# A change to a kernel

A Trainium2 kernel in raw Bass. Each change is traced through the code before it is run; then its result is given, and at the end why.

## The inputs

From the reference program:

~~~python
kernel_name = 'mk_adaln_d1_jaxref_r4_297c4b'
~~~

The reference program's inputs, by name, type and shape:

~~~text
L0_attn_hidden_states: float32 [2, 2048, 256]
L0_attn_ln_gamma: float32 [256]
L0_attn_ln_beta: float32 [256]
L0_attn_W_qkv: float32 [768, 256]
L0_attn_b_qkv: float32 [768]
L0_attn_W_out: float32 [256, 256]
L0_attn_b_out: float32 [256]
L0_ffn_gate_w: float32 [8, 256]
L0_ffn_gate_b: float32 [8]
L0_ffn_w1: float32 [8, 256, 256]
L0_ffn_b1: float32 [8, 256]
L0_ffn_w2: float32 [8, 256, 256]
L0_ffn_b2: float32 [8, 256]
L0_ffn_w3: float32 [8, 256, 256]
L0_ffn_b3: float32 [8, 256]
L0_c: float32 [2, 256]
L0_wmod: float32 [256, 1536]
~~~

## The kernel

This version passes the check below. Parts that the changes do not touch are left out, as marked.

~~~python
import concourse.bass as bass
from concourse import mybir
from contextlib import ExitStack
P = 128
B, S, H = 2, 2048, 256
HEADS, HD = 16, 16
EXPERTS = 8
EPS = 1e-5
FLOOR = 0.25
KC = H // P
CHUNK = 512
CHUNKS = S // CHUNK
TILES = CHUNK // P
STILES = S // P
HEADROWS = B * HEADS
PARTS = 3
TERMS = 6
TROWS = TERMS * HD
HEAD_DMAS = 2 * TERMS
VW = 32
C_COND, C_BQK, C_LNG, C_LNB = 0, 4, 8, 10
C_EB = 12
C_IOTA = 44
NCOLS = 52
R_BV, R_BO, R_GB = 0, H, 2 * H
NROWS = 2 * H + EXPERTS
SA, CA, GA, SB_, CB, GB = range(6)
M_CA, M_SA, M_GA, M_GB = range(4)
def build(nc, x, cols, rows, wmod, wqkv_t, wout_t, gate_t, w1, w2, w3, b3, ident, ident_b, out):
    f32, f32r, bf16, u32 = mybir.dt.float32, mybir.dt.float32r, mybir.dt.bfloat16, mybir.dt.uint32
    ALU, ACT, AX = mybir.AluOpType, mybir.ActivationFunctionType, mybir.AxisListType
    ds = bass.ds
    ctx = ExitStack()
    def sb(name, shape, dt=f32):
        return ctx.enter_context(nc.sbuf_tensor(name, shape, dt))
    def sem(name):
        return ctx.enter_context(nc.semaphore(name))
    with ctx:
        q_parts = nc.dram_tensor("q_parts", [PARTS, HEADROWS * HD, S], bf16, kind="Internal").ap()
        k_parts = nc.dram_tensor("k_parts", [PARTS, HEADROWS * HD, S], bf16, kind="Internal").ap()
# ... lines 41 to 58 left out
        at = [0]
        def piece(n):
            at[0] += n
            return small[:, at[0] - n:at[0]]
        stats2 = piece(B * TILES * 6).rearrange("p (t n) -> p t n", n=6)
        mv2 = piece(B * TILES * 2).rearrange("p (t n) -> p t n", n=2)
# ... lines 65 to 74 left out
        free_at_first = piece(3)
        ctx_sum = [piece(TILES * (HD + 1)).rearrange("p (t n) -> p t n", t=TILES) for _ in range(2)]
        rec = [piece(4) for _ in range(B)]
        logits = sb("logits", [P, STILES, B, EXPERTS])
        mparts = [sb(f"mparts{n}", [P, PARTS, TILES], bf16) for n in range(2)]
        mrows = [sb(f"mrows{n}", [PARTS * TILES, P], bf16) for n in range(2)]
        b3g = sb("b3g", [P, B, H])
        early = ExitStack()
        def sb_early(name, shape, dt=f32):
            return early.enter_context(nc.sbuf_tensor(name, shape, dt))
        vall = sb_early("vall", [P, HEADROWS * STILES * HD])
        pall = sb_early("pall", [P, STILES * CHUNK])
        q6 = sb_early("q6", [P, 2, S], bf16)
        k6 = sb_early("k6", [P, 2, S], bf16)
        vs = sb_early("vs", [P, 2, STILES, VW])
        acc_sb = sb_early("acc_sb", [P, 2, CHUNK])
        xr = sb_early("xr", [P, B, H])
# ... lines 92 to 94 left out
        def sb_late(name, shape, dt=f32):
            return late.enter_context(nc.sbuf_tensor(name, shape, dt))
# ... lines 97 to 100 left out
        with nc.sbuf_tensor("call", [P, HEADROWS * STILES * HD], f32) as call:
# ... lines 102 to 104 left out
        late.close()
        v_heads = vall[:, :].rearrange("p (g t d) -> p g t d", t=STILES, d=HD)
        ctx_q = call[:, :].rearrange("p (n d) -> p n d", d=HD)
        ctx_h = call[:, :].rearrange("p (b h t d) -> p b h t d", b=B, h=HEADS, d=HD)
        s1 = call[:, :].rearrange("p (u b n) -> p u b n", u=4, b=B)
        h_tile = s1[:, 0].rearrange("p b (t f) -> p b t f", f=H)
# ... lines 111 to 118 left out
        t3v = t3[:, :].rearrange("p (u n) -> p u n", u=4)
        k6f = k6[:, :, :].bitcast(f32)
        wqkv = t3[:, 2 * TILES * H:2 * TILES * H + KC * 3 * H].rearrange("p (k n) -> p k n", k=KC)
        c_tile = [k6f[:, b].rearrange("p (t f) -> p t f", f=H) for b in range(B)]
        z_tile = [t3v[:, b].rearrange("p (t f) -> p t f", f=H) for b in range(B)]
        hc_t = ctx_t = [t3v[:, 2 + b].rearrange("p (k s) -> p k s", k=KC) for b in range(B)]
        cwt = [t3v[:, 2 + n, 0:CHUNK] for n in range(2)]
        h_full = t3v[:, 0].rearrange("p (n s) -> p n s", n=2)
        cond_b = t3v[:, 0, 0:KC * B * P].rearrange("p (k b n) -> p k b n", k=KC, b=B)
        gtmp = t3v[:, 1].rearrange("p (a n) -> p a n", a=2)
        GATES = STILES * B * EXPERTS
        gate_wide = [call[:, n * GATES:(n + 1) * GATES].rearrange("p (t e) -> p t e", e=EXPERTS) for n in range(4)]
        gate_slim = [call[:, 4 * GATES + n * STILES * B:4 * GATES + (n + 1) * STILES * B] for n in range(4)]
        gate_p = logits[:, :, :, :].rearrange("p t b e -> p (t b) e")
        gate_w = cw[:, :, :, :].rearrange("p t b e -> p (t b) e")
        GATE_PARTS = [slice(0, (CHUNKS - 1) * TILES * B), slice((CHUNKS - 1) * TILES * B, STILES * B)]
        w3g = gah[:, 0, :, :]
        ps = ctx.enter_context(nc.psum_tensor("ps", [P, 8, CHUNK], f32))
        TB = (0, 6)
        MISC, ACC = 7, 6
        RING = [0, 1, 2, 0, 1, 2, 0, 1, 0, 2, 1, 0, 2, 1, 0, 2]
        BACK = [next(d for d in range(1, 17) if RING[u - d] == RING[u]) for u in range(16)]
        SCORE, ST = 0, 3
        acc_ps = ps[:, ACC, :]
        ctx_ps = ps[:, MISC, :].rearrange("p (t g n) -> p t g n", t=TILES, g=4)
        mt_ps = ps[0:PARTS * TILES, MISC, 0:P // 2].bitcast(bf16)
        cols_in = sem("cols_in")
        const_in = sem("const_in")
        x_in = [sem(f"x_in{n}") for n in range(2)]
        wmod_in = [sem(f"wmod_in{n}") for n in range(2)]
        sig_done = sem("sig_done")
        cond_done = sem("cond_done")
        ca_mm = sem("ca_mm")
        mod_mm = sem("mod_mm")
        gates_done = sem("gates_done")
        fixed_done = sem("fixed_done")
        dve_step = sem("dve_step")
        pool_step = sem("pool_step")
        var_ready = sem("var_ready")
        std_ready = sem("std_ready")
        ln1_done = sem("ln1_done")
        h_ready = sem("h_ready")
        h_first = sem("h_first")
        xr_step = sem("xr_step")
        xr_done = sem("xr_done")
        rest_ready = sem("rest_ready")
        rest_own = sem("rest_own")
        ca_ready = sem("ca_ready")
        ga_copied = sem("ga_copied")
        nmr_ready = sem("nmr_ready")
        y_ready = sem("y_ready")
        xt_mm = sem("xt_mm")
        xn_ready = sem("xn_ready")
        qk_mm = sem("qk_mm")
        v_mm = sem("v_mm")
        part1_ready = sem("part1_ready")
        parts_ready = sem("parts_ready")
        v_ready = sem("v_ready")
        parts_out = [sem(f"parts_out{b}") for b in range(B)]
        head_in = [sem(f"head_in{s}") for s in range(2)]
        v_staged = sem("v_staged")
        scores_mm = sem("scores_mm")
        max_done = sem("max_done")
        top_done = sem("top_done")
        m_parts = sem("m_parts")
        mt_mm = sem("mt_mm")
        mt_copied = sem("mt_copied")
# ... lines 186 to 193 left out
        ctx_done = sem("ctx_done")
        c_copied = sem("c_copied")
        ct_mm = sem("ct_mm")
        ct_ready = sem("ct_ready")
        proj_mm = sem("proj_mm")
        proj_read = sem("proj_read")
        z_ready = sem("z_ready")
        ht_mm = sem("ht_mm")
        ht_ready = sem("ht_ready")
        gate_mm = sem("gate_mm")
        gl_read = sem("gl_read")
        logits_less = sem("logits_less")
        gate_exp = sem("gate_exp")
# ... lines 207 to 224 left out
        CONSTS = 7 * 16
        STEPS = HEADROWS * CHUNKS
        QUADS = STILES // 4
        OPS = 4 * TILES
        FLAT = EXPERTS * CHUNKS
        def wait_apart(eng, semaphore, value):
            eng.wait_ge(semaphore, value)
            eng.nop(nofuse=True)
        def on_two(ap, n):
            return ap.unsqueeze(1).to_broadcast([P, n, ap.shape[1]])
        block = ctx.enter_context(nc.Block())
        @block.sync
        def _(sp):
# ... lines 238 to 255 left out
            def store_parts(c, b):
                sp.wait_ge(parts_ready, c * (4 * B) + 4 * (b + 1))
                for o in range(4):
                    row = (b * KC + o % KC) * P
                    dst = (q_parts, k_parts)[o // KC][:, row:row + P, ds(c * CHUNK, CHUNK)]
                    sp.dma_start(dst.rearrange("r p s -> p r s"), parts[:, b, o]).then_inc(parts_out[b], 16)
# ... lines 262 to 264 left out
            def load_head(g, s):
                for term, (qr, kr) in enumerate(((0, 0), (0, 1), (0, 2), (1, 0), (1, 1), (2, 0))):
                    for dst, src, r in ((q6, q_parts, qr), (k6, k_parts, kr)):
                        sp.dma_start(dst[term * HD:(term + 1) * HD, s, :],
                                     src[r, ds(g * HD, HD), :]).then_inc(head_in[s], 16)
            def load_m(n, par, s, c):
                sp.wait_ge(mt_copied, n + 1)
                for r in range(PARTS):
                    sp.dma_start(q6[TROWS + r:TROWS + r + 1, s, c * CHUNK:(c + 1) * CHUNK],
                                 mrows[par][r * TILES:(r + 1) * TILES, :]).then_inc(m_in[par], 16)
# ... lines 275 to 280 left out
            def steps(i, first, last):
                for s in range(2):
                    if not (last and s == 1):
                        if not (first and s == 0):
                            sp.wait_ge(st_mm, (i * 2 + s) * (CHUNKS * STILES))
                        load_head(i * 2 + (s + 1), 1 - s)
                    for c in range(CHUNKS):
                        if last and s == 1 and c == CHUNKS - 1:
                            continue
                        n = i * (2 * CHUNKS) + (s * CHUNKS + c)
                        load_m(n + 1, (c + 1) % 2, (s + (c + 1) // CHUNKS) % 2, (c + 1) % CHUNKS)
# ... lines 292 to 295 left out
            def load_weights(e):
                for l, w in enumerate((w1, w2, w3)):
                    sp.dma_start(raw[:, l], w[e].rearrange("(k p) n -> p k n", p=P)).then_inc(raw_in, 16)
# ... lines 299 to 311 left out
        def _(pe):
# ... lines 313 to 364 left out
            def scores(n, s, c, u):
                t, kb = u // 4, u % 4
                if not (isinstance(n, int) and n == 0 and u < 3):
                    pe.wait_ge(max_done, n * OPS + (u - BACK[u] + 1))
                q0 = c * CHUNK + t * P
                mm(ps[:, SCORE + RING[u], :], q6[0:TROWS, s, q0:q0 + P],
                   k6[0:TROWS, s, kb * CHUNK:(kb + 1) * CHUNK], start=True, stop=True).then_inc(scores_mm, 1)
            def m_transpose(n, par):
                pe.wait_ge(m_parts, n + 1)
                nc.tensor.transpose(mt_ps, mparts[par][:, :, :].rearrange("p r t -> p (r t)"),
                                    idb[:, :]).then_inc(mt_mm, 1)
            def pv(n, s, q):
                pe.wait_ge(exp_done, n * STILES + 4 * (q + 1))
                if q == 0 and not (isinstance(n, int) and n == 0):
                    pe.wait_ge(acc_out, n)
                for j in range(4):
                    k = 4 * q + j
                    last = mm(ps[32 * j:32 * (j + 1), ACC, :], vs[:, s, k, :], prob[:, k, :],
                              start=(q == 0), stop=(q == QUADS - 1))
                last.then_inc(pv_mm, 1)
            def ctx_out(n, par):
                pe.wait_ge(acc_out, n + 1)
                for t in range(TILES):
                    last = nc.tensor.transpose(ps[:, MISC, t * P:(t + 1) * P], acc_sb[:, par, t * P:(t + 1) * P],
                                               idf[:, :])
                last.then_inc(ctx_mm, 1)
            def steps(i, first, last):
                for s in range(2):
                    for c in range(CHUNKS):
# ... lines 394 to 402 left out
                        for q in range(QUADS):
                            for j in range(4):
                                k = 4 * q + j
                                if not (step0 and k < 3):
                                    pe.wait_ge(exp_done, n * STILES + (k - BACK[k] + 1))
                                mm(ps[:, ST + RING[k], :], k6[0:TROWS + PARTS, s, k * P:(k + 1) * P],
                                   q6[0:TROWS + PARTS, s, c * CHUNK:(c + 1) * CHUNK],
                                   start=True, stop=True).then_inc(st_mm, 1)
# ... lines 411 to 421 left out
                            if q == QUADS - 1 and not step0:
# ... lines 423 to 426 left out
                                ctx_out(n - 1, (c + 1) % 2)
            pe.wait_ge(fixed_done, 1)
            pe.wait_ge(head_in[0], HEAD_DMAS * 16)
            pe.wait_ge(part1_ready, 4 * B * CHUNKS)
# ... lines 431 to 444 left out
            def front(c, first):
                for b in range(B):
                    pe.wait_ge(c_copied, c * B + (b + 1))
                    if b == 0 and not (isinstance(c, int) and c < 2):
                        pe.wait_ge(gl_read, (c - 1) * B)
                    for k in range(KC):
                        for t in range(TILES):
# ... lines 452 to 464 left out
            def back(c):
                for b in range(B):
                    pe.wait_ge(z_ready, c * B + (b + 1))
                    for k in range(KC):
                        for t in range(TILES):
                            last = nc.tensor.transpose(ps[:, TB[b] + k, t * P:(t + 1) * P],
                                                       z_tile[b][:, t, k * P:(k + 1) * P], idf[:, :])
                    last.then_inc(ht_mm, 1)
                for b in range(B):
                    pe.wait_ge(ht_ready, c * (2 * B) + 2 * (b + 1))
# ... lines 475 to 488 left out
            def cw_transpose(m):
                c, b = m // B, m % B
                pe.wait_ge(cw_done, 1 if c < CHUNKS - 1 else 2)
                if m >= 2:
                    pe.wait_ge(cwt_ready, m - 1)
                for t in range(TILES):
                    last = nc.tensor.transpose(ps[0:EXPERTS, 6 + m % 2, t * P:(t + 1) * P],
                                               cw[:, c * TILES + t, b, :], idf[:, :])
                last.then_inc(cwt_mm, 1)
            cw_transpose(0)
            for m in range(B * CHUNKS):
# ... lines 500 to 504 left out
                for t in range(TILES):
                    last = mm(ps[:, 2 + 2 * (m % 2) + t // 2, (t % 2) * H:(t % 2 + 1) * H],
                              cwt[m % 2][:, t * P:(t + 1) * P], b3g[:, m % B, :], start=True, stop=True)
                last.then_inc(b3_mm, 1)
            def three(o, stationary, moving):
                n = 0
                for k in range(KC):
                    for a, m in ((0, 0), (1, 0), (0, 1)):
                        last = mm(o, stationary[a](k), moving[m](k), start=(n == 0), stop=(n == 3 * KC - 1))
                        n += 1
                return last
            pe.wait_ge(ht_low, B * KC * CHUNKS)
            with pe.Fori(0, EXPERTS // 2) as e2:
                for s in range(2):
                    wait_apart(pe, w_split, e2 * 2 + (s + 1))
                    with pe.Fori(0, CHUNKS) as c:
                        f = e2 * (2 * CHUNKS) + c + s * CHUNKS
                        for b in range(B):
                            for fo in range(KC):
                                pe.wait_ge(relu_out, f * 8 + (2 * b + fo + 1))
                                three(ps[:, 2 * b + fo, :],
                                      [lambda k, w=w: w[:, s, 0, k, fo * P:(fo + 1) * P] for w in (wx_h, wx_l)],
                                      [lambda k, h=h: h[:, k, b, ds(c * CHUNK, CHUNK)] for h in (ht_h, ht_l)]
                                      ).then_inc(h_mm, 1)
                        for b in range(B):
                            pe.wait_ge(low_out, f * 8 + (2 * b + 4))
                            for fo in range(KC):
                                three(ps[:, 2 * b + fo, :],
                                      [lambda k, w=w: w[:, s, 1, k, fo * P:(fo + 1) * P] for w in (wx_h, wx_l)],
                                      [lambda k, h=h: h[:, 0, b, k, :] for h in (hid_h, hid_l)]).then_inc(h_mm, 1)
                        for b in range(B):
                            pe.wait_ge(low_out, f * 8 + (4 + 2 * b + 4))
                            for u in range(2):
                                pe.wait_ge(l3_out, f * 4 + (2 * b + u + 1))
                                for t in (2 * u, 2 * u + 1):
                                    last = three(ps[:, 4 + 2 * b + u, (t % 2) * H:(t % 2 + 1) * H],
                                                 [lambda k, h=h: h[:, 1, b, k, t * P:(t + 1) * P]
                                                  for h in (hid_h, hid_l)],
                                                 [lambda k, w=w: w[:, s, 2 + b, k, :] for w in (wx_h, wx_l)])
                                last.then_inc(l3_mm, 1)
        @block.scalar
        def _(act):
            act.wait_ge(cols_in, 16)
            nc.scalar.activation(sig, cs[:, C_COND:C_COND + 4], ACT.Exp, scale=-1.0).then_inc(sig_done, 1)
            def leave_psum():
                act.wait_ge(mod_mm, 1)
                for b in range(B):
                    for m, i in ((M_GA, GA), (M_GB, GB)):
                        nc.scalar.activation(mod[:, b, m], ps[:, 3 * b + i // 2, (i % 2) * H:(i % 2 + 1) * H], ACT.Copy)
                cview = ps[:, 6, 0:2 * KC * B].rearrange("p (m k b) -> p m k b", m=2, k=KC)
                nc.scalar.activation(modc[:, :, :, :], cview, ACT.Copy).then_inc(ga_copied, 1)
            def root(nth):
                act.wait_ge(var_ready, nth + 1)
                nc.scalar.activation(std2, var2, ACT.Sqrt).then_inc(std_ready, 1)
            def first_centred(c):
                act.wait_ge(nmr_ready, c + 1)
                for b in range(B):
                    for t in range(TILES):
                        n = b * TILES + t
                        x_t = xs[:, b, ds(c * TILES + t, 1), :].rearrange("p t f -> p (t f)")
                        last = nc.scalar.activation(h_tile[:, b, t, :], x_t, ACT.Identity,
                                                    scale=rstd2[:, n:n + 1], bias=nmr2[:, n:n + 1])
                    last.then_inc(ln1_done, 1)
            def transposed(c, b):
                act.wait_ge(xt_mm, c * B + (b + 1))
                for k in range(KC):
                    nc.scalar.activation(xn_t[:, b, k, :], ps[:, k, :], ACT.Identity,
                                         scale=cs[:, C_LNG + k:C_LNG + k + 1],
                                         bias=cs[:, C_LNB + k:C_LNB + k + 1]).then_inc(xn_ready, 1)
            def projected(c, b, o, first):
                act.wait_ge(qk_mm, c * (4 * B) + (4 * b + o + 1))
                if b == 1:
                    act.wait_ge(rest_own, c * 4 + (o + 1))
                elif not first:
                    act.wait_ge(rest_ready, c * 4 + (o - 3))
                bias = cs[:, C_BQK + o:C_BQK + o + 1]
                nc.scalar.activation(qk_f[:, o, :], ps[:, 2 + o, :], ACT.Identity, bias=bias)
                nc.scalar.activation(parts[:, b, o, 0, :], ps[:, 2 + o, :], ACT.Identity,
                                     bias=bias).then_inc(part1_ready, 1)
# ... lines 584 to 604 left out
            def acc_copy(n, par):
                act.wait_ge(pv_mm, (n + 1) * QUADS)
                nc.scalar.activation(acc_sb[:, par, :], acc_ps, ACT.Copy).then_inc(acc_out, 1)
            def m_copy(n, par, fresh, in_place):
                if not fresh:
                    act.wait_ge(m_in[par], in_place)
                act.wait_ge(mt_mm, n + 1)
                nc.scalar.activation(mrows[par][:, :], mt_ps, ACT.Copy).then_inc(mt_copied, 1)
            def steps(i, first, last):
                for s in range(2):
                    for c in range(CHUNKS):
                        n = i * (2 * CHUNKS) + (s * CHUNKS + c)
                        step0 = first and s == 0 and c == 0
                        for k in range(STILES):
# ... lines 619 to 621 left out
                            nc.scalar.activation(prob[:, k, :], ps[:, ST + RING[k], :], ACT.Exp,
                                                 scale=HD ** -0.5).then_inc(exp_done, 1)
                            if k == 4 and not step0:
                                if not (first and s == 0 and c < 3):
# ... lines 626 to 641 left out
            def front(c):
                for b in range(B):
                    if not (isinstance(c, int) and c == 0):
                        wait_apart(act, ct_mm, (c - 1) * B + (b + 1))
                    nc.scalar.activation(c_tile[b].rearrange("p t (h d) -> p h t d", d=HD),
                                         ctx_h[:, b, :, ds(c * TILES, TILES), :], ACT.Copy).then_inc(c_copied, 1)
                for b in range(B):
                    act.wait_ge(ct_mm, c * B + (b + 1))
# ... lines 650 to 654 left out
            def gate_exponent(part):
                act.wait_ge(logits_less, part + 1)
                n = GATE_PARTS[part]
                nc.scalar.activation(gate_p[:, n], gate_p[:, n], ACT.Exp).then_inc(gate_exp, 1)
            def back(c, last=False):
# ... lines 660 to 663 left out
                for b in range(B):
                    wait_apart(act, ht_mm, c * B + (b + 1))
                    for k in range(KC):
                        nc.scalar.activation(hc_t[b][:, k, :], ps[:, TB[b] + k, :], ACT.Identity,
# ... lines 668 to 686 left out
                    act.wait_ge(b3_mm, m - 1)
                nc.scalar.activation(cwt[m % 2][0:EXPERTS], ps[0:EXPERTS, 6 + m % 2, :], ACT.Copy).then_inc(cwt_ready, 1)
            act.wait_ge(acc_init, B * CHUNKS)
            with act.Fori(0, EXPERTS // 2) as e2:
                for s in range(2):
                    with act.Fori(0, CHUNKS) as c:
                        f = e2 * (2 * CHUNKS) + c + s * CHUNKS
                        for j in range(8):
                            l, b, fo = j // 4, j // 2 % 2, j % 2
                            bank, bias = ps[:, 2 * b + fo, :], exb[:, s, KC * l + fo:KC * l + fo + 1]
                            act.wait_ge(h_mm, f * 8 + (j + 1))
                            nc.scalar.activation(hid_h[:, l, b, fo, :], bank, ACT.Relu, bias=bias)
                            act.wait_ge(low_out, f * 8 + (j + 1))
                            nc.scalar.activation(h_full[:, j % 2, :], bank, ACT.Relu,
                                                 bias=bias).then_inc(relu_out, 1)
        @block.vector
        def _(dve):
            v = nc.vector
            count = [0]
            def step(ins):
                ins.then_inc(dve_step, 1)
                count[0] += 1
                dve.wait_ge(dve_step, count[0])
            dve.wait_ge(cols_in, 16)
            dve.wait_ge(sig_done, 1)
            step(v.tensor_scalar(mneg, sig, 1.0, None, ALU.add))
            step(v.reciprocal(mres, mneg))
            step(v.tensor_tensor(silu, mres, cs[:, C_COND:C_COND + 4], ALU.mult))
            for k in range(KC):
                v.tensor_copy(cond_b[:, k], silu[:, k * B:(k + 1) * B].unsqueeze(2).to_broadcast([P, B, P])
                              ).then_inc(cond_done, 1)
            step(v.memset(vs[:, :, :, HD:VW], 0.0))
            step(v.memset(b3g[:, :, :], 0.0))
            v.memset(k6[96:128, :, :], 1.0)
            v.memset(vs[:, :, :, HD:HD + 1], 1.0).then_inc(fixed_done, 1)
            LN = 7
            def normalise(src, b, at, nth):
                if b is None:
                    st, ag, rt, vr, sd = stats2, mv2, rstd2, var2, std2
                else:
                    st, ag, rt, vr, sd = stats[b], mv[b], rstd[b], var[b], std[b]
                tiles = B * TILES if b is None else TILES
                for t in range(tiles):
                    last = v.bn_stats(st[:, t, :], src(t))
                last.then_inc(dve_step, 1)
                wait_apart(dve, dve_step, at + 1)
                for t in range(tiles):
                    last = v.bn_aggr(ag[:, t, :], st[:, t, :])
                last.then_inc(dve_step, 1)
                dve.wait_ge(dve_step, at + 2)
                v.tensor_scalar(vr, ag[:, :, 1], EPS, None, ALU.add).then_inc(var_ready, 1)
                dve.wait_ge(std_ready, nth + 1)
                v.reciprocal(rt, sd).then_inc(dve_step, 1)
                dve.wait_ge(dve_step, at + 3)
                v.tensor_tensor(sd, rt, rt, ALU.mult).then_inc(dve_step, 1)
                dve.wait_ge(dve_step, at + 4)
                v.tensor_tensor(sd, sd, vr, ALU.mult).then_inc(dve_step, 1)
                dve.wait_ge(dve_step, at + 5)
                v.tensor_scalar(sd, sd, -0.5, 1.5, ALU.mult, ALU.add).then_inc(dve_step, 1)
                dve.wait_ge(dve_step, at + 6)
                v.tensor_tensor(rt, rt, sd, ALU.mult).then_inc(dve_step, 1)
                dve.wait_ge(dve_step, at + 7)
            def normalise_pair(src, at, nth):
                normalise(lambda t: src(t // TILES, t % TILES), None, at, nth)
            def centred(dst, src, b, t):
                return v.tensor_scalar(dst, src, mv[b][:, t, 0:1], rstd[b][:, t:t + 1], ALU.subtract, ALU.mult)
            def x_tile(b, t):
                return xs[:, b, ds(t, 1), :].rearrange("p t f -> p (t f)")
            LN1 = LN + 1
            def first_norm(c, at):
                normalise_pair(lambda b, t: x_tile(b, c * TILES + t), at, c * 2)
                v.scalar_tensor_tensor(nmr2, mv2[:, :, 0], -1.0, rstd2, ALU.mult, ALU.mult).then_inc(nmr_ready, 1)
                v.tensor_copy(mean1[:, :, ds(c * TILES, TILES)], mv2[:, :, 0].rearrange("p (b t) -> p b t", b=B))
                v.tensor_copy(rstd1[:, :, ds(c * TILES, TILES)], rstd2.rearrange("p (b t) -> p b t", b=B))
            def second_norm(c, at):
                def h_of(b, t):
                    if t == 0:
                        if not (isinstance(c, int) and c == 0):
                            wait_apart(dve, h_ready, c * B + (b + 1 - B))
                    return h_tile[:, b, t, :]
                normalise_pair(h_of, at, c * 2 + 1)
                for b in range(B):
                    for t in range(TILES):
                        last = centred(y_tile[:, b, t, :], h_tile[:, b, t, :], b, t)
                    last.then_inc(y_ready, 1)
            def split(c, b, at, first=False):
                for o in range(4):
                    if b == 0:
                        left = rest_v
                        if not (first and o == 0):
                            wait_apart(dve, parts_ready, c * (4 * B) + o)
                        dve.wait_ge(part1_ready, c * (4 * B) + (o + 1))
                        v.tensor_tensor(left, qk_f[:, o, :], parts[:, b, o, 0, :], ALU.subtract).then_inc(rest_own, 1)
                        dve.wait_ge(rest_own, c * 4 + (o + 1))
                    else:
                        left = rest[o]
                        dve.wait_ge(rest_ready, c * 4 + (o + 1))
                    v.tensor_copy(parts[:, b, o, 1, :], left).then_inc(dve_step, 1)
                    dve.wait_ge(dve_step, at + o + 1)
                    v.tensor_tensor(parts[:, b, o, 2, :], left, parts[:, b, o, 1, :],
                                    ALU.subtract).then_inc(parts_ready, 1)
                for u in range(2):
                    dve.wait_ge(v_mm, c * (2 * B) + (2 * b + u + 1))
                    v.tensor_tensor(
                        v_heads[:, b * HEADS:(b + 1) * HEADS, ds(c * TILES + 2 * u, 2), :].rearrange(
                            "p h t d -> p t h d"),
                        ps[:, 6 + u, :].rearrange("p (t h d) -> p t h d", t=2, d=HD),
                        on_two(rs[:, R_BV:R_BV + H], 2).rearrange("p t (h d) -> p t h d", d=HD),
                        ALU.add).then_inc(v_ready, 1)
            NORMS, SPLITS = 2 * LN, B * 4
            def pair(c, at, first):
                first_norm(c + 1, at)
                at += LN
                if not first:
                    split(c - 1, 1, at)
                    at += 4
                split(c, 0, at, first)
                second_norm(c + 1, at + 4)
            dve.wait_ge(x_in[0], 16 * B)
            base = count[0]
            first_norm(0, base)
            count[0] = base + LN
            dve.wait_ge(ca_mm, 1)
            for b in range(B):
                def blk(i):
                    return ps[:, 3 * b + i // 2, (i % 2) * H:(i % 2 + 1) * H]
                v.tensor_scalar(mod[:, b, M_CA], blk(CA), 1.0, None, ALU.add)
                last = v.tensor_copy(mod[:, b, M_SA], blk(SA))
            last.then_inc(ca_ready, 1)
            dve.wait_ge(ca_ready, 1)
            for b in range(B):
                dve.wait_ge(ln1_done, b + 1)
                h = h_tile[:, b]
                step(v.tensor_tensor(h, h, on_two(mod[:, b, M_CA], TILES), ALU.mult))
                v.tensor_tensor(h, h, on_two(mod[:, b, M_SA], TILES), ALU.add).then_inc(h_first, 1)
            dve.wait_ge(h_first, B)
            dve.wait_ge(x_in[1], 16 * B * (CHUNKS - 1))
            base = count[0]
            second_norm(0, base)
            base += LN
            dve.wait_ge(const_in, CONSTS)
            pair(0, base, True)
            base += NORMS + 4
            with dve.Fori(1, CHUNKS - 1) as c:
                pair(c, c * (NORMS + SPLITS) + (base - (NORMS + SPLITS)), False)
            base += (NORMS + SPLITS) * (CHUNKS - 2)
            split(CHUNKS - 2, 1, base)
            split(CHUNKS - 1, 0, base + 4)
            base += SPLITS
            dve.wait_ge(ga_copied, 1)
            count[0] = base
            v.tensor_scalar(modc[:, 1], modc[:, 1], 1.0, None, ALU.add)
            for b in range(B):
                g2 = mod[:, b, M_GA:M_GB + 1].rearrange("p m f -> p (m f)")
                v.tensor_scalar(gtmp[:, 0], g2, 0.0, 2.0, ALU.is_ge, ALU.mult)
                step(v.tensor_scalar(gtmp[:, 1], g2, -1.0, FLOOR, ALU.mult, ALU.max))
                step(v.tensor_tensor(gtmp[:, 1], g2, gtmp[:, 1], ALU.max))
                step(v.scalar_tensor_tensor(g2, gtmp[:, 0], -1.0, gtmp[:, 1], ALU.add, ALU.mult))
                v.tensor_tensor(gah[:, b, 0], mod[:, b, M_GA], mod[:, b, M_CA], ALU.mult)
                step(v.tensor_tensor(gtmp[:, 0, 0:H], mod[:, b, M_SA], rs[:, R_BO:R_BO + H], ALU.add))
                step(v.tensor_tensor(gah[:, b, 1], gtmp[:, 0, 0:H], mod[:, b, M_GA], ALU.mult))
                v.tensor_tensor(b3g[0:EXPERTS, b], b3s[:, :], mod[0:EXPERTS, b, M_GB], ALU.mult).then_inc(gates_done, 1)
            base = count[0]
            split(CHUNKS - 1, 1, base)
            base += 4
            def maximum(n, par, o):
                dve.wait_ge(scores_mm, n * OPS + (o + 1))
                if o == 0 and not (isinstance(n, int) and n < 2):
                    dve.wait_ge(top_done, n - 1)
                v.tensor_reduce(mx[par][:, o // 4, o % 4:o % 4 + 1], ps[:, SCORE + RING[o], :],
                                AX.X, ALU.max).then_inc(max_done, 1)
            def top(n, par, fresh):
                dve.wait_ge(max_done, (n + 1) * OPS)
                if not fresh:
                    dve.wait_ge(m_parts, n - 1)
                v.tensor_reduce(mtop[par], mx[par], AX.X, ALU.max).then_inc(top_done, 1)
            def context_sum(n, par):
                dve.wait_ge(ctx_mm, n + 1)
                if not (isinstance(n, int) and n < 2):
                    dve.wait_ge(ctx_done, n - 1)
                v.tensor_reduce(ctx_sum[par], ctx_ps[:, :, :, 0:HD + 1].rearrange("p t g n -> p t n g"),
                                AX.X, ALU.add).then_inc(ctx_read, 1)
            def context_rec(n, par):
                dve.wait_ge(ctx_read, n + 1)
                v.reciprocal(rec[par], ctx_sum[par][:, :, HD]).then_inc(rec_ready, 1)
            def steps(i, first, last):
                for s in range(2):
                    for c in range(CHUNKS):
                        n = i * (2 * CHUNKS) + (s * CHUNKS + c)
                        for o in range(OPS):
                            if not (last and s == 1 and c >= 2):
                                maximum(n + 2, c % 2, o)
                            if o == 1 and not (last and s == 1 and c == CHUNKS - 1):
                                top(n + 1, (c + 1) % 2, first and s == 0 and c == 0)
                            if not (first and s == 0 and c < 2):
                                if o == 3:
                                    context_sum(n - 2, c % 2)
                                elif o == 5:
                                    context_rec(n - 2, c % 2)
            for n in range(2):
                for o in range(OPS):
                    maximum(n, n, o)
                if n == 0:
                    top(0, 0, True)
            steps(0, True, False)
            with dve.Fori(1, HEADROWS // 2 - 1) as i:
                steps(i, False, False)
            steps(HEADROWS // 2 - 1, False, True)
            for n in (STEPS - 2, STEPS - 1):
                context_sum(n, n % 2)
                context_rec(n, n % 2)
            def proj_add(c, at):
                for b in range(B):
                    dve.wait_ge(proj_mm, c * B + (b + 1))
                    for u in range(2):
                        xt = xs[:, b, ds(c * TILES + 2 * u, 2), :]
                        last = v.tensor_tensor(xt, xt, ps[:, 2 + 2 * b + u, :].rearrange("p (t f) -> p t f", f=H),
                                               ALU.add)
                    last.then_inc(proj_read, 1)
                wait_apart(dve, proj_read, c * B + B)
                normalise_pair(lambda b, t: x_tile(b, c * TILES + t), at, c + 2 * CHUNKS)
                for b in range(B):
                    for t in range(TILES):
                        last = centred(z_tile[b][:, t, :], x_tile(b, c * TILES + t), b, t)
                    last.then_inc(z_ready, 1)
            def gate_logits(c):
                for b in range(B):
                    dve.wait_ge(gate_mm, c * B + (b + 1))
                    v.tensor_tensor(logits[:, ds(c * TILES, TILES), b, :],
                                    ps[:, b, 0:TILES * EXPERTS].rearrange("p (t e) -> p t e", e=EXPERTS),
                                    on_two(rs[:, R_GB:R_GB + EXPERTS], TILES), ALU.add).then_inc(gl_read, 1)
            dve.wait_ge(xr_done, HEADROWS // 2)
            left, where, one, two = gate_wide
            highest, at_highest, total, inv = gate_slim
            def over(a):
                return a.unsqueeze(2).to_broadcast([P, a.shape[1], EXPERTS])
            def gate_less(part):
                n = GATE_PARTS[part]
                step(v.tensor_reduce(highest[:, n], gate_p[:, n], AX.X, ALU.max))
                v.tensor_tensor(gate_p[:, n], gate_p[:, n], over(highest[:, n]), ALU.subtract).then_inc(logits_less, 1)
            def gate_choose(part):
                n = GATE_PARTS[part]
                g_, l_, w_, o_, t_ = (a[:, n] for a in (gate_p, left, where, one, two))
                iota = on_two(cs[:, C_IOTA:C_IOTA + EXPERTS], n.stop - n.start)
                dve.wait_ge(gate_exp, part + 1)
                step(v.tensor_reduce(total[:, n], g_, AX.X, ALU.add))
                step(v.reciprocal(inv[:, n], total[:, n]))
                step(v.tensor_tensor(l_, g_, over(inv[:, n]), ALU.mult))
                step(v.tensor_copy(g_, l_))
                for chosen in (o_, t_):
                    step(v.tensor_reduce(highest[:, n], l_, AX.X, ALU.max))
                    step(v.tensor_tensor(w_, l_, over(highest[:, n]), ALU.is_lt))
                    step(v.scalar_tensor_tensor(w_, w_, float(EXPERTS), iota, ALU.mult, ALU.add))
                    step(v.tensor_reduce(at_highest[:, n], w_, AX.X, ALU.min))
                    step(v.tensor_tensor(chosen, iota, over(at_highest[:, n]), ALU.is_equal))
                    if chosen is o_:
                        step(v.scalar_tensor_tensor(l_, o_, -2.0, l_, ALU.mult, ALU.add))
                wide = [P, n.stop - n.start, EXPERTS]
                v.tensor_tensor(o_, o_, g_[:, :, 0:1].to_broadcast(wide), ALU.mult)
                step(v.tensor_tensor(t_, t_, g_[:, :, 1:2].to_broadcast(wide), ALU.mult))
                v.tensor_tensor(gate_w[:, n], o_, t_, ALU.add).then_inc(cw_done, 1)
            proj_add(0, base)
            with dve.Fori(1, CHUNKS - 1) as c:
                gate_logits(c - 1)
                wait_apart(dve, ht_mm, c * B)
                proj_add(c, c * LN + base)
            gate_logits(CHUNKS - 2)
            dve.wait_ge(gl_read, B * (CHUNKS - 1))
            dve.wait_ge(c_copied, B * CHUNKS)
            count[0] = base + LN * (CHUNKS - 1)
            gate_less(0)
            dve.wait_ge(ht_mm, (CHUNKS - 1) * B)
            proj_add(CHUNKS - 1, count[0])
            count[0] += LN
            gate_choose(0)
            gate_logits(CHUNKS - 1)
            dve.wait_ge(gl_read, B * CHUNKS)
            gate_less(1)
            gate_choose(1)
            for m in range(B * CHUNKS):
                c, b = m // B, m % B
                dve.wait_ge(b3_mm, m + 1)
                for u in range(2):
                    xt = xs[:, b, c * TILES + 2 * u:c * TILES + 2 * u + 2, :]
                    last = v.tensor_tensor(xt, xt, ps[:, 2 + 2 * (m % 2) + u, :].rearrange(
                        "p (t f) -> p t f", f=H), ALU.add)
                last.then_inc(acc_init, 1)
            dve.wait_ge(acc_init, B * CHUNKS)
            v.memset(free_at_first[:, 0:1], 0.0).then_inc(relu_out, 4)
            v.memset(free_at_first[:, 1:2], 0.0).then_inc(l3_out, 4)
            v.memset(free_at_first[:, 2:3], 0.0).then_inc(low_out, 2)
            with dve.Fori(0, EXPERTS // 2) as e2:
                for s in range(2):
                    with dve.Fori(0, CHUNKS) as c:
                        f = e2 * (2 * CHUNKS) + c + s * CHUNKS
                        for j in range(8):
                            l, b, fo = j // 4, j // 2 % 2, j % 2
                            dve.wait_ge(relu_out, f * 8 + (4 + j + 1))
                            v.tensor_tensor(hid_l[:, l, b, fo, :], h_full[:, j % 2, :],
                                            hid_h[:, l, b, fo, :].bitcast(f32), ALU.subtract).then_inc(low_out, 1)
                        for b in range(B):
                            for u in range(2):
                                dve.wait_ge(l3_mm, f * 4 + (2 * b + u + 1))
                                for t in (2 * u, 2 * u + 1):
                                    tile = xs[:, b, ds(c * TILES + t, 1), :].rearrange("p t f -> p (t f)")
                                    w = cw[:, ds(c * TILES + t, 1), b, ds(e2 * 2 + s, 1)].rearrange(
                                        "p t e -> p (t e)")
                                    last = v.scalar_tensor_tensor(
                                        tile, ps[:, 4 + 2 * b + u, (t % 2) * H:(t % 2 + 1) * H], w, tile,
                                        ALU.mult, ALU.add)
                                last.then_inc(l3_out, 1)
        @block.gpsimd
        def _(pool):
            g = nc.gpsimd
            pool.wait_ge(ca_ready, 1)
            def modulate(c, b, at):
                h = h_tile[:, b]
                pool.wait_ge(ln1_done, c * B + (b + 1))
                g.tensor_tensor(h, h, on_two(mod[:, b, M_CA], TILES), ALU.mult).then_inc(pool_step, 1)
                pool.wait_ge(pool_step, at)
                g.tensor_tensor(h, h, on_two(mod[:, b, M_SA], TILES), ALU.add).then_inc(h_ready, 1)
            def leave(c, o, first):
                if not first:
                    pool.wait_ge(parts_ready, c * (4 * B) + (o + 1 - 4 * B + 4))
                pool.wait_ge(part1_ready, c * (4 * B) + (4 + o + 1))
                g.tensor_tensor(rest[o], qk_f[:, o, :], parts[:, 1, o, 0, :], ALU.subtract).then_inc(rest_ready, 1)
            def pair(c, first, last):
                if not last:
                    for b in range(B):
                        modulate(c + 1, b, c * B + (b + 1))
                for o in range(4):
                    leave(c, o, first)
            pair(0, True, False)
            with pool.Fori(1, CHUNKS - 1) as c:
                pair(c, False, False)
            pair(CHUNKS - 1, False, True)
            base = B * (CHUNKS - 1)
            def stage_v(gi, s):
                g.tensor_copy(vs[:, s, :, 0:HD], v_heads[:, ds(gi, 1), :, :].rearrange(
                    "p g t d -> p (g t) d")).then_inc(v_staged, 1)
            def residual(i):
                for b in range(B):
                    x_t = xs[:, b, ds(i * 1, 1), :].rearrange("p t f -> p (t f)")
                    r = xr[:, b]
                    wide = [P, H]
                    chain = ((r, x_t, mean1[:, b, ds(i * 1, 1)].to_broadcast(wide), ALU.subtract),
# ... lines 1033 to 1039 left out
            STEP = 5
            def m_prepare(n, par, fresh):
                at = n * STEP + base
                if not fresh:
                    pool.wait_ge(mt_mm, n - 1)
                wait_apart(pool, top_done, n + 1)
                pa = mparts[par]
                g.tensor_scalar(mneg, mtop[par], -1.0, None, ALU.mult).then_inc(pool_step, 1)
                wait_apart(pool, pool_step, at + 1)
                g.tensor_copy(pa[:, 0, :], mneg).then_inc(pool_step, 1)
# ... lines 1050 to 1057 left out
            def context(n, par):
                wait_apart(pool, rec_ready, n + 1)
                g.tensor_tensor(ctx_q[:, ds(n * TILES, TILES), :], ctx_sum[par][:, :, 0:HD],
                                rec[par].unsqueeze(2).to_broadcast([P, TILES, HD]),
                                ALU.mult).then_inc(ctx_done, 1)
            def steps(i, first, last):
# ... lines 1064 to 1076 left out
            pool.wait_ge(v_ready, 2 * B * CHUNKS)
            pool.wait_ge(fixed_done, 1)
            stage_v(0, 0)
            m_prepare(0, 0, True)
# ... lines 1081 to 1120 left out
            PER = 9
# ... lines 1122 to 1128 left out
def kernel(**inputs):
# ... lines 1130 to 1134 left out
    def columns(v):
        return v.reshape(-1, KC, P).transpose(2, 0, 1).reshape(P, -1)
    def repeated(v):
        return np.broadcast_to(v.reshape(1, -1), (P, v.size))
    cond = a["c"].reshape(B, KC, P).transpose(2, 1, 0).reshape(P, KC * B)
    cols = np.concatenate([cond, columns(a["attn_b_qkv"][:2 * H]), columns(a["attn_ln_gamma"]),
# ... lines 1141 to 1153 left out
    aps = {n: nc.dram_tensor(n, v.shape, mybir.dt.from_np(v.dtype), kind="ExternalInput").ap()
           for n, v in arrays.items()}
    out = nc.dram_tensor("out", (B, S, H), mybir.dt.float32, kind="ExternalOutput").ap()
    build(nc, out=out, **aps)
    return run_bass_kernel_spmd(nc, [arrays], core_ids=[0]).results[0]["out"]
~~~

## The check

Each version is built for the chip and then run in the instruction-level simulator with its race detector on. The run must end, and the outputs must be finite and agree with the reference within bounds. A version can fail by a data race, a semaphore race, a deadlock, NaN or inf, wrong values, a read of memory that it has not written, or a refusal by the build. The simulator fills memory that was never written with NaN and refuses most reads of bytes that still belong to an earlier tile.

## Change 1, to the kernel above

~~~diff
--- before.py
+++ after.py
@@ -151,6 +151,7 @@
         ca_mm = sem("ca_mm")
         mod_mm = sem("mod_mm")
         gates_done = sem("gates_done")
+        fills = sem("fills")
         fixed_done = sem("fixed_done")
         dve_step = sem("dve_step")
         pool_step = sem("pool_step")
@@ -715,12 +716,8 @@
             for k in range(KC):
                 v.tensor_copy(cond_b[:, k], silu[:, k * B:(k + 1) * B].unsqueeze(2).to_broadcast([P, B, P])
                               ).then_inc(cond_done, 1)
-            step(v.memset(vs[:, :, :, HD:VW], 0.0))
-            step(v.memset(b3g[:, :, :], 0.0))
-            v.memset(k6[96:128, :, :], 1.0)
-            v.memset(vs[:, :, :, HD:HD + 1], 1.0).then_inc(fixed_done, 1)
             LN = 7
-            def normalise(src, b, at, nth):
+            def normalise(src, b, at, nth, between=None):
                 if b is None:
                     st, ag, rt, vr, sd = stats2, mv2, rstd2, var2, std2
                 else:
@@ -729,6 +726,8 @@
                 for t in range(tiles):
                     last = v.bn_stats(st[:, t, :], src(t))
                 last.then_inc(dve_step, 1)
+                if between:
+                    at += between(at + 1)
                 wait_apart(dve, dve_step, at + 1)
                 for t in range(tiles):
                     last = v.bn_aggr(ag[:, t, :], st[:, t, :])
@@ -746,8 +745,8 @@
                 dve.wait_ge(dve_step, at + 6)
                 v.tensor_tensor(rt, rt, sd, ALU.mult).then_inc(dve_step, 1)
                 dve.wait_ge(dve_step, at + 7)
-            def normalise_pair(src, at, nth):
-                normalise(lambda t: src(t // TILES, t % TILES), None, at, nth)
+            def normalise_pair(src, at, nth, between=None):
+                normalise(lambda t: src(t // TILES, t % TILES), None, at, nth, between)
             def centred(dst, src, b, t):
                 return v.tensor_scalar(dst, src, mv[b][:, t, 0:1], rstd[b][:, t:t + 1], ALU.subtract, ALU.mult)
             def x_tile(b, t):
@@ -834,6 +833,7 @@
             split(CHUNKS - 1, 0, base + 4)
             base += SPLITS
             dve.wait_ge(ga_copied, 1)
+            dve.wait_ge(fixed_done, 1)
             count[0] = base
             v.tensor_scalar(modc[:, 1], modc[:, 1], 1.0, None, ALU.add)
             for b in range(B):
@@ -895,7 +895,7 @@
             for n in (STEPS - 2, STEPS - 1):
                 context_sum(n, n % 2)
                 context_rec(n, n % 2)
-            def proj_add(c, at):
+            def proj_add(c, at, between=None):
                 for b in range(B):
                     dve.wait_ge(proj_mm, c * B + (b + 1))
                     for u in range(2):
@@ -904,7 +904,7 @@
                                                ALU.add)
                     last.then_inc(proj_read, 1)
                 wait_apart(dve, proj_read, c * B + B)
-                normalise_pair(lambda b, t: x_tile(b, c * TILES + t), at, c + 2 * CHUNKS)
+                normalise_pair(lambda b, t: x_tile(b, c * TILES + t), at, c + 2 * CHUNKS, between)
                 for b in range(B):
                     for t in range(TILES):
                         last = centred(z_tile[b][:, t, :], x_tile(b, c * TILES + t), b, t)
@@ -947,17 +947,22 @@
                 v.tensor_tensor(gate_w[:, n], o_, t_, ALU.add).then_inc(cw_done, 1)
             proj_add(0, base)
             with dve.Fori(1, CHUNKS - 1) as c:
-                gate_logits(c - 1)
-                wait_apart(dve, ht_mm, c * B)
-                proj_add(c, c * LN + base)
-            gate_logits(CHUNKS - 2)
-            dve.wait_ge(gl_read, B * (CHUNKS - 1))
-            dve.wait_ge(c_copied, B * CHUNKS)
-            count[0] = base + LN * (CHUNKS - 1)
-            gate_less(0)
-            dve.wait_ge(ht_mm, (CHUNKS - 1) * B)
-            proj_add(CHUNKS - 1, count[0])
-            count[0] += LN
+                def logits_before(at):
+                    gate_logits(c - 1)
+                    wait_apart(dve, ht_mm, c * B)
+                    return 0
+                proj_add(c, c * LN + base, logits_before)
+            def less_before(at):
+                gate_logits(CHUNKS - 2)
+                dve.wait_ge(gl_read, B * (CHUNKS - 1))
+                dve.wait_ge(c_copied, B * CHUNKS)
+                count[0] = at
+                gate_less(0)
+                dve.wait_ge(ht_mm, (CHUNKS - 1) * B)
+                return 1
+            base += LN * (CHUNKS - 1)
+            proj_add(CHUNKS - 1, base, less_before)
+            count[0] = base + LN + 1
             gate_choose(0)
             gate_logits(CHUNKS - 1)
             dve.wait_ge(gl_read, B * CHUNKS)
@@ -998,6 +1003,11 @@
         @block.gpsimd
         def _(pool):
             g = nc.gpsimd
+            g.memset(vs[:, :, :, HD + 1:VW], 0.0)
+            g.memset(vs[:, :, :, HD:HD + 1], 1.0)
+            g.memset(b3g[:, :, :], 0.0).then_inc(fills, 1)
+            pool.wait_ge(fills, 1)
+            g.memset(k6[96:128, :, :], 1.0).then_inc(fixed_done, 1)
             pool.wait_ge(ca_ready, 1)
             def modulate(c, b, at):
                 h = h_tile[:, b]
~~~

### Trace

1. Hunks, in order.
- Adds semaphore `fills`.
- Removes four DVE memsets (`vs`, `b3g`, `k6[96:128]`, `vs` column `HD`), two `step` counts on `dve_step` and the `fixed_done` increment; `normalise` gains `between`.
- `normalise` calls `between(at + 1)` after the `bn_stats` increment and shifts `at`.
- `normalise_pair` passes `between` on.
- DVE gains `dve.wait_ge(fixed_done, 1)` before the gate block.
- `proj_add` takes `between`, then passes it on (two hunks).
- `gate_logits`, the `ht_mm`, `gl_read`, `c_copied` waits and `gate_less(0)` move inside `proj_add`; touches PSUM banks 0 to 5, `xs`, `logits`, `highest`, `z_tile`, `dve_step`.
- GpSimd gains four memsets, `fills` and the `fixed_done` increment.

2. Legality. The memsets write SBUF only, and `g.memset` is a GpSimd operation. `k6[96:128]` starts at partition 96 with 32 partitions. No buffer is added.

3. The removed block. Its waits were two `dve_step` waits, counted through `count[0]`; `base = count[0]` is now 3 instead of 5 and every later value derives from it. The three remaining `step` calls still precede `first_norm(0, base)`. The prologue counts stay consistent.

4. GpSimd memsets against each other. Columns `HD + 1:VW` (17 to 31) and column 16 of `vs` are disjoint, and `stage_v` writes columns 0 to 15, so every column still has a writer. `fills` sits on the third memset. Does it cover the first two? The Trainium skill, "TensorE: Matmul & The Clock Gate", states that the GpSimd queue is strict FIFO per Q7 core. All three memsets span 128 partitions, so each core finishes its share of the `vs` fills before its `b3g` share, and the increment needs all eight cores. `pool.wait_ge(fills, 1)` then precedes the `k6` memset, so `fixed_done` = 1 stands behind all four. The `vs` readers are also behind `pool.wait_ge(fixed_done, 1)` and `stage_v`.

5. Readers of the fills. PE has `pe.wait_ge(fixed_done, 1)` before the attention matmuls that read `k6[0:TROWS + PARTS]` = partitions 0 to 98. `load_head` writes partitions 0 to 95 only. The DVE write `b3g[0:EXPERTS, b]` was ordered by a `step`; it now follows `dve.wait_ge(fixed_done, 1)`, which closes the write-after-write. `c_tile` overlays `k6`, but ACT writes it after attention. `fixed_done` is still incremented once, before `pool.wait_ge(ca_ready, 1)`, with no dependence on DVE, so no cycle arises. The allocations at lines 92 to 104, but for `call`, are left out; the old memsets ran at the same early point on the same names.

6. `dve_step` in the loop. Let `base` = b0 at `proj_add(0, base)`, which ends at b0+7. Trip c=1: `at` = b0+7, `bn_stats` makes b0+8, `logits_before` returns 0 and increments only `gl_read`; the wait is b0+8, the end b0+14. Trip c=2 ends at b0+21. `at += 0` on the loop expression yields the same value.

7. `dve_step` in the last chunk. `base` becomes b0+21. `bn_stats` increments to b0+22. `less_before` gets b0+22 and sets `count[0]` to it; the `step` in `gate_less` increments to b0+23 and waits for b0+23. Could one increment meet a wait meant for another? Two increments are outstanding, but b0+23 needs both. The return of 1 makes `at` = b0+22, so `wait_apart(dve, dve_step, at + 1)` is b0+23, already met and covering `bn_stats`. The six remaining increments end at `at + 7` = b0+29, and `count[0] = base + LN + 1` = b0+29. The counts agree.

8. Order against PE. DVE now waits for `proj_mm` of chunk c before `gate_logits(c - 1)` raises `gl_read`. PE's `front(c)` waits `gl_read >= (c - 1) * B`: front(2) needs 2, given by `gate_logits(0)` inside `proj_add(1)`, which needs front(1); front(3) needs 4, given inside `proj_add(2)`, which needs front(2). So front(c) is met whichever side of back(c-1) it is issued. `gate_logits(c - 1)` needs `gate_mm` from back(c-1), which needs `z_ready` of chunk c-1, raised in `proj_add(c - 1)`, earlier on DVE.

9. Does front(c) depend on `gate_logits(c - 1)` elsewhere? The rest of `front` and `back` on PE and ACT is left out. The printed waits, `c_copied`, `ct_mm`, `z_ready`, `ht_ready`, `ht_mm`, name no such dependence. If the `gl_read` wait for chunk c-2 guards banks 0 and 1 for front(c), then front(c) is issued before the gate matmuls of chunk c-1, and `proj_mm` of c does not lie behind them. The last `dve.wait_ge(c_copied, B * CHUNKS)` is met once front(3) has run, which `proj_mm` >= 8 implies.

10. PSUM banks. `gate_logits` reads banks 0 and 1; `proj_add` reads banks 2 to 5. The read of banks 0 and 1 for chunk c-1 comes later than before. The next PE writers are `back(c)` transposes into `TB[0] + k` = banks 0, 1, behind `z_ready` of chunk c, and front(c+1), behind `gl_read >= c * B`. `z_ready` of chunk c is raised after `between` and six waited `dve_step` increments on the DVE queue, which the Trainium skill, "PSUM — Partial Sum Buffer", gives as strict FIFO. Before the change this pair was ordered through the same queue and `z_ready`.

11. `z_tile`. The `centred` writes of chunk c overwrite what PE transposes in back(c-1). `wait_apart(dve, ht_mm, c * B)` (2, 4) and `ht_mm >= 6` still precede those writes, since `between` runs before the end of `normalise`. The part of `proj_add` that now runs ahead of the wait touches `xs`, banks 2 to 5 and `stats2` only.

12. `gate_less(0)` inside `normalise`. It reads `logits` for tiles of chunks 0 to 2 after `gl_read >= 6`, and writes `highest` in `call` after `c_copied >= 8`, both kept. `stats2` and `mv2` lie in `small` and are untouched. The subtract raising `logits_less` follows its `step`. `gate_choose(0)` rewrites `highest` after `gate_exp >= 1`, which lies behind that subtract. `bn_stats` and `bn_aggr` keep no engine state between them here beyond `st`, which the b0+23 wait protects.

13. Weighing. No printed line gives an unordered access, a miscounted wait or a cycle. The riskiest new accesses are the two `vs` memsets without their own increment, closed by `pool.wait_ge(fills, 1)` ahead of the `fixed_done` memset, and the DVE write to `b3g`, closed by `dve.wait_ge(fixed_done, 1)`. The residual risk is a deadlock through PE lines left out in `front` and `back`. The forecast is a pass.

Verdict before the run: it passes the check (chance of passing: 85 in 100).

### Result

The version failed with a data race.

~~~text
RaceCondition: Serialization hazard (Pool instruction with Q7 core 0 writing SBUF partitions 96-111 then Pool instruction with Q7 core 6 writing SBUF partitions 96-111): the earlier instruction is Pool instruction #8 and engine Pool is only synchronized with Pool instructions through #7 when the current instruction issues; two Q7 cores both reading, or both writing, the same 16 SBUF partitions at the same time can corrupt data and hang the Pool engine (seen on trn2 hardware). Make the Pool engine wait for the earlier instruction's completion before it issues the current one.
Earlier instruction:
I-8680 :  PL Memset wait:S[fills]>=1 out=[dt.bfloat16@k6_set+393216:[[4096, 32], [1, 4096]]] mode=Const constant=16256  update:S[fixed_done]++1
Current instruction:
I-8683 :  PL TensorTensor wait:S[ln1_done]>=3 out=[dt.float32@call_set:[[8192, 128], [1, 1024]]] in=[dt.float32@call_set:[[8192, 128], [1, 1024]], dt.float32@mod_set:[[2048, 128], [0, 4], [1, 256]]] op=AluOpType.mult  update:S[pool_step]++1
~~~

## Trying a fix

The earlier line is the added memset of `k6[96:128]`: 32 partitions, `fixed_done`++1. Pool cores are counted from an operand's start partition, so its core 0 writes 96-111 and core 1 writes 112-127. The current line is the first multiply of `modulate(1, 0)`: `c * B + (b + 1)` = 3 gives its `ln1_done>=3`, and over 128 partitions core 6 writes 96-111. `fills` covers the earlier memsets only; neither `ca_ready` nor `ln1_done` proves that Pool #8 has completed. Moving this memset from DVE to Pool set it off. Pool must wait for `fixed_done` before any compute instruction that follows. The existing wait before `stage_v` is too late. Directly after the memset, the wait covers every `modulate` and `leave`. The other three added memsets start at partition 0 and are already waited for.

~~~diff
--- before.py
+++ after.py
@@ -1009,4 +1009,5 @@
             pool.wait_ge(fills, 1)
             g.memset(k6[96:128, :, :], 1.0).then_inc(fixed_done, 1)
+            pool.wait_ge(fixed_done, 1)
             pool.wait_ge(ca_ready, 1)
             def modulate(c, b, at):
~~~

The `k6` memset must complete on all its cores before Pool reaches the `ca_ready` wait, so core 0 and core 6 cannot overlap on 96-111. `fixed_done` still rises once, from an instruction that depends only on `fills`, so no count changes and no cycle arises. No memory is added. The remaining risk is a fault in the moved gate work or left-out PE lines that this early stop hid; the printed counts agree, so a pass is likely. Chance of passing: 84 in 100.

The patched version passed the check.

The run confirms that the completion wait after the `k6` memset removes the race, and the check found no second fault behind it; no chip ran the patched version. It is a cure. The whole change is kept, and no compute overlap is given up except the one at fault, since Pool's next printed line already waits for `ca_ready`. The same wait placed after that line would order the pair as well.

## Why change 1 failed

The deciding rule comes from the message: two Q7 cores writing the same 16 partitions need a completion wait between them, although `k6` and `call` are different tensors. The Trainium skill, "GPSIMD Engine Reference", states that consecutive Pool instructions are no barrier between cores. In the passing kernel this memset ran on VectorE, so no Q7 core was involved. The message reports corruption and hangs seen on trn2; a chip was not run.

The trace in hindsight. Step 4 guarded the `k6` memset on one side only: "`pool.wait_ge(fills, 1)` then precedes the `k6` memset". No step visited the next GpSimd compute instruction, the multiply in `modulate`. Step 2 noted that "`k6[96:128]` starts at partition 96 with 32 partitions" and closed on legality. Step 4 applied per-core FIFO to the 128-partition fills and never asked which cores run the 32-partition one.

The code held the hint: the `fills` wait sits just before the only GpSimd fill not spanning 128 partitions, ordering tensors that share no bytes, and has no counterpart directly after it. Step 5 used the PE and DVE waits on `fixed_done`, and step 4 used GpSimd's own, which stands before `stage_v(0, 0)`, after every `modulate`. Step 13 therefore named the wrong riskiest accesses, and its "No printed line gives an unordered access" is false. The `dve_step` counts of steps 6 and 7 recount correctly and stand in the patched version.

To carry over. When a compute instruction such as the fill of `k6[96:128]` moves to GpSimd, count the cores from the start partition of each operand, and do the same for its GpSimd neighbours before and after it. Where two different cores would both write, or both read, the same 16 partitions, even of different tensors, check that GpSimd waits for the earlier instruction's completion before it issues the later one.
